# A change to a kernel

A Trainium2 kernel in Tile. Each change is traced through the code before it is run; then its result is given, and at the end why.

## The inputs

The reference program's inputs, by name, type and shape:

~~~text
x: float32 [4, 64, 64, 256]
L0_conv_in_w: float32 [256, 256]
L0_conv_in_b: float32 [256]
L0_conv_out_w: float32 [256, 256]
L0_conv_out_b: float32 [256]
L0_conv_off_w: float32 [256, 144]
L0_conv_off_b: float32 [144]
L0_conv_mask_w: float32 [256, 72]
L0_conv_mask_b: float32 [72]
L0_conv_dw_k: float32 [256, 1, 3, 3]
L0_conv_bn_g: float32 [256]
L0_conv_bn_b: float32 [256]
L0_conv_bn_m: float32 [256]
L0_conv_bn_v: float32 [256]
L1_attn_Wt: float32 [256, 32]
L1_attn_Wx: float32 [32, 256]
L1_attn_bh: float32 [32]
L1_attn_Wa: float32 [32, 1]
L1_attn_ba: float32 [1]
L1_ffn_attention_mask: float32 [8, 1, 1, 4096]
L1_ffn_wr: float32 [256, 1]
L1_ffn_br: float32 [1]
L1_ffn_w1: float32 [256, 1024]
L1_ffn_b1: float32 [1024]
L1_ffn_w2: float32 [1024, 256]
L1_ffn_b2: float32 [256]
~~~

## The kernel

This version passes the check below. Parts that the changes do not touch are left out, as marked.

~~~python
import functools
from contextlib import ExitStack, contextmanager
from types import SimpleNamespace
import concourse.bass as bass
import concourse.tile as tile
from concourse import mybir
from concourse._compat import with_exitstack
from concourse.masks import make_identity
F32 = mybir.dt.float32
I32 = mybir.dt.int32
AF = mybir.ActivationFunctionType
ALU = mybir.AluOpType
AX = mybir.AxisListType
PSUM = bass.MemoryType.PSUM
P = 128
NB, H, W, C = 4, 64, 64, 256
L = H * W
NT = L // P
CC = C // P
G, K2 = 8, 9
GP = G * K2
CG = C // G
GH = G // CC
PITCH = 66
MP = 68
NPOS = MP * MP
SLAB = 8
WIN = 5
ND = WIN * WIN
CH = 1024
STEPS = 440
U = 32
QB = 512
NQ = L // QB
PVB = 8
REACH = 40.0
KH = 2048
FF = 1024
NSEL = L // 2 - 1
NSORT = L // 2
@with_exitstack
def layers_kernel(ctx: ExitStack, tc: tile.TileContext, a, out: bass.AP):
# ... lines 43 to 47 left out
    def scratch(name, shape, dtype=F32):
        return [nc.dram_tensor(f"{name}{n}", shape, dtype, kind="Internal").ap() for n in range(NB)]
    xp_d = scratch("xp", [CC, P, MP * MP])
    tab_d = scratch("tab", [NPOS * G, 2 * CG])
    raw_d = scratch("raw", [L, 3 * GP])
    wt_d = scratch("wt", [CC, GH * ND, L])
    t_d = scratch("t", [L + P, C])
# ... lines 55 to 57 left out
    const = ctx.enter_context(tc.tile_pool(name="const", bufs=1))
    def load_const(pool, name, shape, src):
        t = pool.tile(shape, F32, name=name)
        nc.sync.dma_start(out=t, in_=src)
        return t
    def load_columns(pool, name, src):
        n = src.shape[0] // P
        return load_const(pool, name, [P, n, 1], src.rearrange("(k p o) -> p k o", p=P, o=1))
    def load_rows(pool, name, src):
        return load_const(pool, name, [P, src.shape[0]], src.partition_broadcast(P))
    ident = const.tile([P, P], F32, name="ident")
    make_identity(nc, ident)
    perm = const.tile([P, CG, GH], F32, name="perm")
    nc.vector.tensor_copy(perm, ident.rearrange("p (g e) -> p e g", g=GH))
    permf = perm.rearrange("p e g -> p (e g)")
    eps5 = const.tile([P, 1], F32, name="eps5")
    nc.vector.memset(eps5, 1e-5)
    one_c = const.tile([P, 1], F32, name="one_c")
    nc.vector.memset(one_c, 1.0)
    large = const.tile([P, NB], I32, name="large")
    wide = const.tile([1, NB], I32, name="wide")
    omax = const.tile([P, NB, NT], F32, name="omax")
    tmv = const.tile([P, NT, 2], F32, name="tmv")
    wr = load_rows(const, "wr", a["L1_ffn_wr"].rearrange("d o -> (d o)"))
    br = load_rows(const, "br", a["L1_ffn_br"])
    txy = const.tile([P, 2, GP], F32, name="txy")
    gi = const.tile([P, GP], F32, name="gi")
    with tc.tile_pool(name="iot", bufs=1) as iot:
        it = iot.tile([P, 3, GP], I32, name="it")
# ... lines 87 to 91 left out
    def inv_std(pool, var, n, tag):
        r = pool.tile([P, n], F32, tag=tag, name=tag)
        nc.scalar.activation(r, var, AF.Sqrt, bias=eps5)
        nc.vector.reciprocal(r, r)
        return r
    cb = ctx.enter_context(tc.tile_pool(name="cb", bufs=1))
    outw = load_const(cb, "outw", [P, CC, C], a["L0_conv_out_w"].rearrange("(k p) f -> p k f", p=P))
    outwp = cb.tile([P, CC, C], F32, name="outwp")
    outb = load_rows(cb, "outb", a["L0_conv_out_b"])
    ba = load_rows(cb, "ba", a["L1_attn_ba"])
    wqk = cb.tile([P, CC, 4, U], F32, name="wqk")
    bqk = cb.tile([P, 1], F32, name="bqk")
    wa2 = cb.tile([P, 1], F32, name="wa2")
    nc.sync.dma_start(out=wqk[:, :, 0, :], in_=a["L1_attn_Wt"].rearrange("(k p) u -> p k u", p=P))
    nc.vector.memset(bqk, 0.0)
    nc.vector.memset(wa2, 0.0)
    for j in range(2):
        nc.sync.dma_start(out=bqk[U * j : U * j + U], in_=a["L1_attn_bh"].rearrange("(u o) -> u o", o=1))
        nc.sync.dma_start(out=wa2[U * j : U * j + U], in_=a["L1_attn_Wa"])
    nc.vector.tensor_scalar(bqk[U : 2 * U], bqk[U : 2 * U], -1.0, None, ALU.mult)
    nc.vector.tensor_scalar(wa2[U : 2 * U], wa2[U : 2 * U], -1.0, None, ALU.mult)
    war = load_rows(cb, "war", a["L1_attn_Wa"].rearrange("u o -> (u o)"))
    top = cb.tile([P, 1], F32, name="top")
    nshift = cb.tile([P, 1], F32, name="nshift")
# ... lines 116 to 119 left out
    sel = cb.tile([P, 2, P], F32, name="sel")
    csel = cb.tile([P, 2], F32, name="csel")
    with tc.tile_pool(name="selp", bufs=1) as sp, tc.tile_pool(name="ps_c", bufs=2, space=PSUM) as ps_c:
        wxr = load_const(sp, "wxr", [U, C], a["L1_attn_Wx"])
        for k in range(CC):
            pw = ps_c.tile([P, C], F32, tag="pw", name="pow")
            nc.tensor.matmul(pw, permf, outw[:, k, :], start=True, stop=True)
            nc.vector.tensor_copy(outwp[:, k, :], pw)
            px = ps_c.tile([P, U], F32, tag="pw", name="px")
# ... lines 129 to 132 left out
        ip = sp.tile([P, 2], I32, name="ip")
        fp = sp.tile([P, 2], F32, name="fp")
# ... lines 135 to 138 left out
        grp = sp.tile([P, 4], F32, name="grp")
        bit = sp.tile([P, P], I32, name="bit")
        bitf = sp.tile([P, P], F32, name="bitf")
        acc = sp.tile([P, P], F32, name="acc")
        for blk, (size, first, count) in enumerate(((5, 0, 4), (6, 20, 2))):
# ... lines 144 to 150 left out
            )
            nc.vector.memset(acc, 0.0)
            for b in range(size):
                nc.gpsimd.iota(
                    bit, pattern=[[0, P >> (b + 1)], [1, 2], [0, 1 << b]], base=0, channel_multiplier=0
                )
                nc.vector.tensor_copy(bitf, bit)
                nc.vector.tensor_scalar(grp[:, 3:4], grp[:, 2:3], float(b), 2.0, ALU.is_equal, ALU.mult)
                nc.vector.tensor_scalar(bitf, bitf, fp[:, 0:1], grp[:, 3:4], ALU.is_equal, ALU.mult)
                nc.vector.tensor_add(acc, acc, bitf)
            nc.gpsimd.iota(bit, pattern=[[1, count], [0, P // count]], base=0, channel_multiplier=0)
            nc.vector.tensor_copy(bitf, bit)
            nc.vector.tensor_scalar(bitf, bitf, grp[:, 1:2], None, ALU.is_equal)
            nc.vector.tensor_mul(sel[:, blk], acc, bitf)
            pc = ps_c.tile([P, 1], F32, tag="pw", name="pc")
            nc.tensor.matmul(pc, sel[: 2 * U, blk], wa2[: 2 * U], start=True, stop=True)
            nc.vector.tensor_scalar(csel[:, blk : blk + 1], pc, 0.5, None, ALU.mult)
    below = cb.tile([P, P], F32, name="below")
    nc.gpsimd.memset(below, 1.0)
    nc.gpsimd.affine_select(
        out=below, in_=below, compare_op=ALU.is_gt, fill=0.0, base=0, pattern=[[1, P]], channel_multiplier=-1
    )
    ones = cb.tile([P, P], F32, name="ones")
    nc.vector.memset(ones, 1.0)
    tok = cb.tile([P, NT, 2], F32, name="tok")
    slotr = cb.tile([P, P], F32, name="slotr")
    spare = cb.tile([P, 1], F32, name="spare")
    part = cb.tile([P, 1], I32, name="part")
    nibble = cb.tile([P, 15], I32, name="nibble")
    nc.gpsimd.iota(nibble, pattern=[[1, 15]], base=1, channel_multiplier=0)
    with tc.tile_pool(name="iot2", bufs=1) as iot:
        it = iot.tile([P, NT], I32, name="it2")
        nc.gpsimd.iota(it, pattern=[[P, NT]], base=0, channel_multiplier=1)
        nc.vector.memset(tok, 1.0)
        nc.vector.tensor_copy(tok[:, :, 0], it)
        it3 = iot.tile([P, P], I32, name="it3")
        nc.gpsimd.iota(it3, pattern=[[1, P]], base=0, channel_multiplier=0)
        nc.vector.tensor_copy(slotr, it3)
        nc.gpsimd.iota(part, pattern=[[0, 1]], base=0, channel_multiplier=1)
        nc.vector.tensor_copy(spare, part)
        nc.vector.tensor_scalar(spare, spare, float(L), None, ALU.add)
    def rows(i):
        return slice(i * P, (i + 1) * P)
    S = SimpleNamespace(bank=True, wants=False, gather=True, left=0, tables=[], listing=True)
    def bank_taken():
        S.wants = not S.bank
        return S.wants
    @contextmanager
    def scope(*pools):
        with ExitStack() as st:
            for name, bufs, psum in pools:
                kw = {"space": PSUM} if psum else {}
                setattr(S, name, st.enter_context(tc.tile_pool(name=name, bufs=bufs, **kw)))
            yield
            for name, _, _ in pools:
                delattr(S, name)
    keep = tc.keep_in_program_order
    in_order = mybir.DependencyInfo(mybir.DependencyClass.Sync, mybir.DependencyReason.DATA)
    class Pinned:
        def __init__(self, engine):
            self.engine = engine
        def __getattr__(self, name):
            op = getattr(self.engine, name)
            return lambda *args, **kw: keep(op(*args, **kw))
    pinned = Pinned(nc.vector)
    def offsets_and_weights(images, slab, rows_bufs):
        vec, pe = pinned, Pinned(nc.tensor)
        ca = S.a_one
        inw = load_const(ca, "inw", [P, CC, C], a["L0_conv_in_w"].rearrange("(k p) f -> p k f", p=P))
        inwp = ca.tile([P, CC, CC, CG, GH], F32, name="inwp")
        for k in range(CC):
            nc.vector.tensor_copy(inwp[:, k], inw[:, k].rearrange("p (f g e) -> p f e g", f=CC, g=GH))
        inb = load_columns(ca, "inb", a["L0_conv_in_b"])
        inbp = ca.tile([P, CC], F32, name="inbp")
        pb = S.a_t.tile([P, CC], F32, tag="pt", name="pb")
        nc.tensor.matmul(pb, permf, inb.rearrange("p k o -> p (k o)"), start=True, stop=True)
        nc.vector.tensor_copy(inbp, pb)
        womr = ca.tile([P, CC, 2 * GP], F32, name="womr")
        nc.sync.dma_start(out=womr, in_=a["L0_conv_off_w"].rearrange("(k p) f -> p k f", p=P))
        wom = ca.tile([P, CC, 3 * GP], F32, name="wom")
        nc.sync.dma_start(out=wom[:, :, 2 * GP :], in_=a["L0_conv_mask_w"].rearrange("(k p) f -> p k f", p=P))
        for k in range(CC):
            nc.vector.tensor_copy(
                wom[:, k, : 2 * GP].rearrange("p (o s) -> p o s", o=2),
                womr[:, k].rearrange("p (s o) -> p o s", o=2),
            )
        ombr = load_rows(ca, "ombr", a["L0_conv_off_b"])
        omb = ca.tile([P, 1, 3 * GP], F32, name="omb")
        nc.sync.dma_start(out=omb[:, 0, 2 * GP :], in_=a["L0_conv_mask_b"].partition_broadcast(P))
        nc.vector.tensor_copy(
            omb[:, 0, : 2 * GP].rearrange("p (o s) -> p o s", o=2), ombr.rearrange("p (s o) -> p o s", o=2)
        )
        dwk = load_const(ca, "dwk", [P, CC, K2], a["L0_conv_dw_k"].rearrange("(k p) o i j -> p k (o i j)", p=P))
        bng = load_columns(ca, "bng", a["L0_conv_bn_g"])
        bnb = load_columns(ca, "bnb", a["L0_conv_bn_b"])
        bnm = load_columns(ca, "bnm", a["L0_conv_bn_m"])
        bnv = load_columns(ca, "bnv", a["L0_conv_bn_v"])
        bns = inv_std(ca, bnv.rearrange("p k o -> p (k o)"), CC, "bns")
        nc.vector.tensor_mul(bns, bns, bng.rearrange("p k o -> p (k o)"))
        bnsh = ca.tile([P, CC], F32, name="bnsh")
        nc.vector.tensor_mul(bnsh, bns, bnm.rearrange("p k o -> p (k o)"))
        nc.vector.tensor_sub(bnsh, bnb.rearrange("p k o -> p (k o)"), bnsh)
        gavg = ca.tile([P, P // 8, 8], F32, name="gavg")
        nc.gpsimd.memset(gavg, 0.125)
        for base, sign in ((0, 1), (7, -1)):
            nc.gpsimd.affine_select(
                out=gavg, in_=gavg, compare_op=ALU.is_ge, fill=0.0, base=base,
                pattern=[[-8 * sign, P // 8], [0, 8]], channel_multiplier=sign,
            )
        xps = [ca.tile([P, CC, 16 * MP + 1], F32, name=f"xp{i}") for i in range(rows_bufs)]
        for xp in xps:
            nc.gpsimd.memset(xp, 0.0)
        diag = ca.tile([P, CC, K2, P], F32, name="diag")
        for k in (1, 0):
            for tap in range(K2):
                nc.vector.tensor_scalar(diag[:, k, tap], ident, dwk[:, k, tap : tap + 1], None, ALU.mult)
        def front(n):
            xn = S.a_xn.tile([P, CC, PITCH, PITCH], F32, tag="xn", name="xn")
            xns[n] = xn
            for k in range(CC):
                for e in (0, PITCH - 1):
                    nc.gpsimd.memset(xn[:, k, e, :], 0.0)
                    nc.gpsimd.memset(xn[:, k, :, e : e + 1], 0.0)
            st = S.a_sm.tile([P, CC, 8, 6], F32, tag="st", name="st")
            mv = S.a_sm.tile([P, CC, 2], F32, tag="mv", name="mv")
            gm = S.a_sm.tile([P, CC], F32, tag="gm", name="gm")
            gv = S.a_sm.tile([P, CC], F32, tag="gv", name="gv")
            gavgf = gavg.rearrange("p a b -> p (a b)")
            xts, ptfs, pgs = {}, {}, []
            def load(s):
                xts[s] = S.a_ld.tile([P, 4, C], F32, tag="xt", name="xt")
                nc.sync.dma_start(
                    out=xts[s], in_=x_d[n, s * 512 : (s + 1) * 512].rearrange("(t p) c -> p t c", p=P)
                )
            def turned(s):
                if s == 0:
                    load(0)
                    load(1)
                xt = xts.pop(s)
                ptfs[s] = []
                for k in range(CC):
                    pt = S.a_t.tile([P, 4, P], F32, tag="pt", name="pt")
                    for t in range(4):
                        pe.transpose(pt[:, t, :], xt[:, t, k * P : (k + 1) * P], ident)
                    ptf = pt.rearrange("p t q -> p (t q)")
                    nc.scalar.copy(
                        xn[:, k, 1 + 8 * s : 9 + 8 * s, 1 : 1 + W],
                        ptf.rearrange("p (r w) -> p r w", w=W),
                    )
                    ptfs[s].append(ptf)
                if s + 2 < 8:
                    load(s + 2)
            def counted(s):
                for k, ptf in enumerate(ptfs.pop(s)):
                    vec.bn_stats(st[:, k, s, :], ptf)
            def of_group(src):
                pgs.append(S.a_t.tile([P, CC], F32, tag="pt", name="pg"))
                pe.matmul(pgs[-1], gavgf, src, start=True, stop=True)
            def means():
                for k in range(CC):
                    vec.bn_aggr(mv[:, k, :], st[:, k].rearrange("p s f -> p (s f)"))
            def variances():
                vec.tensor_copy(gm, pgs[0])
                vec.tensor_sub(gv, mv[:, :, 0], gm)
                vec.tensor_mul(gv, gv, gv)
                vec.tensor_add(gv, gv, mv[:, :, 1])
            def normalised():
                gr = inv_std(S.a_sm, pgs[1], CC, "gr")
                vec.scalar_tensor_tensor(gm, gm, -1.0, gr, ALU.mult, ALU.mult)
                for k in range(CC):
                    inner = xn[:, k, 1 : 1 + H, 1 : 1 + W]
                    nc.scalar.activation(
                        inner, inner, AF.Identity, bias=gm[:, k : k + 1], scale=gr[:, k : k + 1]
                    )
# ... lines 325 to 339 left out
        def image(at):
# ... lines 341 to 343 left out
            def projection(s):
                xp = xps[s % len(xps)]
                for h in range(2):
                    for f in range(CC):
                        pm = S.a_m.tile([P, 8, W], F32, tag="pm", name="pm")
# ... lines 349 to 362 left out
                for o in range(0, 16 * MP, P):
# ... lines 364 to 366 left out
                    pt = S.a_t.tile([P, 2, CC, P], F32, tag="pt", name="ptc")
                    tb = S.a_ld.tile([P, CC, GH, 2, CG], F32, tag="tb", name="tb")
                    for c in range(2):
                        for f in range(CC):
                            pe.transpose(pt[:m, c, f, :], xp[:, f, o + c : o + c + m], ident)
                        nc.scalar.copy(tb[:m, :, :, c, :], pt[:m, c].rearrange("p f (e g) -> p f g e", g=GH))
                    nc.scalar.dma_start(out=tabw[q0 + o : q0 + o + m], in_=tb[:m].rearrange("p f g c e -> p (f g c e)"))
            x1s, raws, w5s = {}, {}, {}
            def convolution(s):
                x1 = S.a_wk.tile([P, CC, slab * P], F32, tag="x1", name="x1")
                x1s[s] = x1
                r0 = 2 * slab * s
                for k in range(CC):
                    if k == 0 and not at:
                        acc = x1[:, 0].rearrange("p (r w) -> p r w", w=W)
                        for tap in range(K2):
                            src = xn[:, 0, r0 + tap // 3 : r0 + tap // 3 + 2 * slab, tap % 3 : tap % 3 + W]
                            if tap == 0:
                                vec.tensor_scalar(acc, src, dwk[:, 0, 0:1], None, ALU.mult)
                            else:
                                vec.scalar_tensor_tensor(
                                    acc, src, dwk[:, 0, tap : tap + 1], acc, ALU.mult, ALU.add
                                )
                        nc.scalar.activation(x1[:, 0], x1[:, 0], AF.Silu, bias=bnsh[:, 0:1], scale=bns[:, 0:1])
                        continue
                    for o in range(0, slab * P, 512):
                        pc = S.a_m.tile([P, 8, W], F32, tag="pm", name="pc")
                        for tap in range(K2):
                            r = r0 + o // W + tap // 3
                            pe.matmul(
                                pc, diag[:, k, tap], xn[:, k, r : r + 8, tap % 3 : tap % 3 + W],
                                start=(tap == 0), stop=(tap == K2 - 1),
                            )
                        nc.scalar.activation(
                            x1[:, k, o : o + 512], pc.rearrange("p r w -> p (r w)"), AF.Silu,
                            bias=bnsh[:, k : k + 1], scale=bns[:, k : k + 1],
                        )
            def taps(s):
                x1 = x1s.pop(s)
                raw = S.a_wk.tile([P, slab, 3 * GP], F32, tag="raw", name="raw")
                for t in range(0, slab, 2):
                    po = S.a_m.tile([P, 2, 3 * GP], F32, tag="pm", name="po")
                    for j in range(2):
                        for k in range(CC):
                            pe.matmul(
                                po[:, j, :], x1[:, k, (t + j) * P : (t + j + 1) * P], wom[:, k, :],
                                start=(k == 0), stop=(k == CC - 1),
                            )
                    vec.tensor_tensor(
                        raw[:, t : t + 2, :], po, omb.to_broadcast([P, 2, 3 * GP]), ALU.add
                    )
                m3 = raw[:, :, 2 * GP :].rearrange("p t (g k) -> p t g k", k=K2)
                red = S.a_sm.tile([P, slab, G, 1], F32, tag="red", name="red")
                rbc = red.to_broadcast([P, slab, G, K2])
                vec.tensor_reduce(red, m3, AX.X, ALU.max)
                vec.tensor_tensor(m3, m3, rbc, ALU.subtract)
                nc.scalar.activation(m3, m3, AF.Exp)
                raws[s] = raw, m3, red, rbc
            def window(s):
                raw, m3, red, rbc = raws.pop(s)
                vec.tensor_reduce(red, m3, AX.X, ALU.add)
                vec.reciprocal(red, red)
                vec.tensor_tensor(m3, m3, rbc, ALU.mult)
                nc.sync.dma_start(
                    out=raw_d[n][s * slab * P : (s + 1) * slab * P].rearrange("(t p) j -> p t j", p=P), in_=raw
                )
                off = raw[:, :, : 2 * GP]
                hat = S.a_w1p.tile([P, 3, slab, 2 * GP], F32, tag="hat", name="hat")
                nc.scalar.activation(hat[:, 0], off, AF.Relu, scale=-1.0)
                nc.scalar.activation(hat[:, 2], off, AF.Relu)
                nc.scalar.activation(hat[:, 1], off, AF.Abs)
                vec.tensor_reduce(omax[:, n, s * slab : (s + 1) * slab], hat[:, 1], AX.X, ALU.max)
                yield
                nc.scalar.activation(hat[:, 1], hat[:, 1], AF.Identity, scale=-1.0, bias=one_c)
                w5 = S.a_wk.tile([P, slab * G, WIN, WIN], F32, tag="w5", name="w5")
                w5s[s] = w5
                vec.memset(w5, 0.0)
                for ey in range(3):
                    my = S.a_w1p.tile([P, slab, GP], F32, tag="my", name="my")
                    vec.tensor_mul(my, raw[:, :, 2 * GP :], hat[:, ey, :, GP:])
                    for ex in range(3):
                        mxy = S.a_w1p.tile([P, slab, GP], F32, tag="mxy", name="mxy")
                        vec.tensor_mul(mxy, my, hat[:, ex, :, :GP])
                        blk = w5[:, :, ex : ex + 3, ey : ey + 3]
                        vec.tensor_tensor(
                            blk, blk, mxy.rearrange("p t (g i j) -> p (t g) i j", i=3, j=3), ALU.add
                        )
                    yield
            def turn(s):
                w5 = w5s.pop(s)
                w5t = w5.rearrange("p (t f g) i j -> p t f (g i j)", t=slab, f=CC)
                for t in range(0, slab, 4):
                    for f in range(CC):
                        pt = S.a_t.tile([P, 4, P], F32, tag="pt", name="ptw")
                        for j in range(4):
                            pe.transpose(pt[: GH * ND, j, :], w5t[:, t + j, f, :], ident)
                        wT = S.a_ld.tile([P, 512], F32, tag="wT", name="wT")
                        nc.scalar.copy(wT[: GH * ND], pt[: GH * ND].rearrange("p t q -> p (t q)"))
                        o = (s * slab + t) * P
                        nc.scalar.dma_start(out=wt_d[n][f, :, o : o + 512], in_=wT[: GH * ND])
            return SimpleNamespace(
                projection=projection, convolution=convolution, taps=taps, window=window, turn=turn
            )
        ns = NT // slab
        nothing = (lambda: None,) * 4
        after, last = {}, None
        ahead = image(0)
        ahead.convolution(0)
        for i in range(len(images) * ns):
            at, s = divmod(i, ns)
            if s == 0:
                cur = ahead
                after = front(images[at + 1]) if at + 1 < len(images) else {}
            one, two, three, four = after.get(s, nothing)
            cur.taps(s)
            one()
            if s + 1 < ns:
                cur.convolution(s + 1)
            elif at + 1 < len(images):
                ahead = image(at + 1)
                ahead.convolution(0)
            if i >= ns // 2:
                yield i
            window = cur.window(s)
            three()
            next(window)
            if i >= ns // 2:
                yield i
            two()
            if s % 2 == 0:
                rows16 = cur.projection(s // 2)
                next(rows16)
            else:
                next(rows16, None)
            if last:
                last[0].turn(last[1])
            last = cur, s
            for _ in range(3):
                next(window)
                if i >= ns // 2:
                    yield i
            four()
        last[0].turn(last[1])
    def positions(fl, vec):
        pp = S.ps_m.tile([P, 2, NT], F32, tag="pm", name="pp")
        nc.tensor.matmul(pp[:, 0, :], below, fl, start=True, stop=True)
        nc.tensor.matmul(pp[:, 1, :], ones, fl, start=True, stop=True)
        before = [S.two.tile([P, NT], F32, tag=f"bf{i}", name=f"bf{i}") for i in range(2)]
        vec.tensor_copy(before[0], pp[:, 1, :])
        for i in range(5):
            w = 1 << i
            vec.tensor_copy(before[1][:, :w], before[0][:, :w])
            vec.tensor_add(before[1][:, w:], before[0][:, w:], before[0][:, : NT - w])
            before.reverse()
        sl = before[1]
        vec.tensor_sub(sl, before[0], pp[:, 1, :])
        vec.tensor_add(sl, sl, pp[:, 0, :])
        return sl, before[0][:, NT - 1 :]
    def list_tokens(n):
        while bank_taken():
            yield
        fl = S.two.tile([P, NT], F32, tag="fl", name="fl")
        nc.vector.tensor_scalar(fl, omax[:, n, :], 1.0, None, ALU.is_gt)
# ... lines 530 to 534 left out
        pl = S.ps_m.tile([P, 2], F32, tag="pm", name="pl")
        for i in range(NT):
            if i % 2 == 0:
                oh = S.sb.tile([P, 2, P], F32, tag="oh", name="oh")
                nc.vector.tensor_tensor(
                    oh, slotr.rearrange("p (o q) -> p o q", o=1).to_broadcast([P, 2, P]),
                    sl[:, i : i + 2].rearrange("p (t o) -> p t o", o=1).to_broadcast([P, 2, P]), ALU.is_equal,
                )
            nc.tensor.matmul(pl, oh[:, i % 2], tok[:, i, :], start=(i == 0), stop=(i == NT - 1))
        ls = S.two.tile([P, 2], F32, tag="ls", name="ls")
        nc.vector.tensor_copy(ls, pl)
        uf = S.smp.tile([P, 1], F32, tag="uf", name="uf")
# ... lines 547 to 550 left out
    def exact_rows(n, uf, out_rows):
        ui = S.smp.tile([P, 1], I32, tag="ui", name="ui")
        nc.vector.tensor_copy(ui, uf)
        rf = S.smp.tile([P, 1], F32, tag="rf", name="rf")
        nc.vector.tensor_scalar(rf, uf, float(L - 1), None, ALU.min)
        ri = S.smp.tile([P, 4], I32, tag="rii", name="rii")
# ... lines 557 to 561 left out
        hw = S.smp.tile([P, 2], F32, tag="hw", name="hw")
        nc.vector.tensor_copy(hw, ri[:, 2:4])
        rw = S.dn.tile([P, 3 * GP], F32, tag="rw", name="rw")
# ... lines 565 to 568 left out
        xr = S.sb.tile([P, C], F32, tag="xr", name="xre")
# ... lines 570 to 574 left out
        pos = S.dn.tile([P, 2, GP], F32, tag="pos", name="pos")
# ... lines 576 to 581 left out
        ti = S.dn.tile([P, 2, GP], I32, tag="tii", name="tii")
        fl = S.dn.tile([P, 2, GP], F32, tag="flo", name="flo")
        gt = S.dn.tile([P, 2, GP], F32, tag="gtt", name="gtt")
# ... lines 585 to 594 left out
        wg = S.dn.tile([P, GP, 2, 2], F32, tag="wg", name="wg")
# ... lines 596 to 600 left out
        so = S.dn.tile([P, G, CG], F32, tag="so", name="so")
        for g in range(G):
            ga = S.dn.tile([P, K2, 2, 2, CG], F32, tag="ga", name="ga")
# ... lines 604 to 615 left out
            wv = wg[:, g * K2 : (g + 1) * K2].rearrange("p s r (c o) -> p (s r c) o", o=1)
            keep(nc.vector.tensor_tensor(gf, gf, wv.to_broadcast([P, 4 * K2, CG]), ALU.mult))
            for e in (slice(0, CG // 2), slice(CG // 2, CG)):
                yield True
# ... lines 620 to 625 left out
        pt = S.ps_m.tile([P, CC, P], F32, tag="pm", name="pso")
# ... lines 627 to 629 left out
        sT = S.dn.tile([P, CC, P], F32, tag="sT", name="sT")
# ... lines 631 to 634 left out
        pm = S.ps_m.tile([P, C], F32, tag="pm", name="pme")
        for k in range(CC):
            nc.tensor.matmul(pm, sT[:, k, :], outw[:, k, :], start=(k == 0), stop=(k == CC - 1))
        tt = S.dn.tile([P, C], F32, tag="tte", name="tte")
# ... lines 639 to 641 left out
    def put_rows(n, ui, tt):
        nc.gpsimd.indirect_dma_start(
            out=t_d[n], out_offset=bass.IndirectOffsetOnAxis(ap=ui, axis=0), in_=tt, in_offset=None
        )
    def sample_image(n, sums=1):
        S.left = STEPS
# ... lines 648 to 652 left out
        def matmuls(c, ac, i):
            g = c * (CH // P) + i
            xr = S.sb.tile([P, 2, C], F32, tag="xr", name="xr")
            nc.sync.dma_start(out=xr, in_=x_d[n, g * P : (g + 2) * P].rearrange("(t p) c -> p t c", p=P))
            pm = S.ps_m.tile([P, 2, C], F32, tag="pm", name="pmo")
            for j in range(2):
# ... lines 659 to 663 left out
            keep(nc.gpsimd.tensor_add(
                xr, xr, outb.rearrange("p (o c) -> p o c", o=1).to_broadcast([P, 2, C])
            ))
            def add():
                (nc.vector if sums == 1 else pinned).tensor_add(xr, pm, xr)
                nc.sync.dma_start(
                    out=t_d[n][g * P : (g + 2) * P].rearrange("(t p) c -> p t c", p=P), in_=xr
                )
            return add
        late, adds = [], []
        def outputs():
            while adds:
                adds.pop(0)()
            for _ in range(min(2, len(late))):
                adds.append(late.pop(0)())
        for c in range(L // CH):
            ac = S.dn.tile([P, CC, CH], F32, tag="ac", name="ac", bufs=sums)
            for f in range(CC):
                xs = S.dn.tile([P, CH // W + 4, MP], F32, tag="xs2", name="xs2")
                o = c * (CH // W) * MP
                nc.sync.dma_start(
                    out=xs.rearrange("p r w -> p (r w)"), in_=xp_d[n][f, :, o : o + (CH // W + 4) * MP]
                )
                for d in range(ND):
                    wb = S.dn.tile([P, CH], F32, tag="wb", name="wb", bufs=2)
                    nc.sync.dma_start(
                        out=wb, in_=wt_d[n][f, d : GH * ND : ND, c * CH : (c + 1) * CH].partition_broadcast(CG)
                    )
                    src = xs[:, d % WIN : d % WIN + CH // W, d // WIN : d // WIN + W]
                    if d == 0:
                        pr = ac[:, f, :]
                    else:
                        prt = S.dn.tile([P, CH], F32, tag="prd", name="prd")
# ... lines 697 to 734 left out
        S.left = 0
    def sample_any(n):
# ... lines 737 to 739 left out
        ):
            cur = S.two.tile([P, 1], F32, tag="cur", name="cur")
# ... lines 742 to 748 left out
    def normalise(v, mv):
        r = inv_std(S.two, mv[:, :, 1], NT, "lnr")
        for i in range(NT):
            nc.vector.tensor_scalar(
                v[:, i, :C], v[:, i, :C], mv[:, i, 0:1], r[:, i : i + 1], ALU.subtract, ALU.mult
            )
    def row_stats(mv, row, vec=nc.vector):
        st = S.sb.tile([P, 6], F32, tag="st", name="st2")
        vec.bn_stats(st, row)
        vec.bn_aggr(mv, st)
    def load_tokens(v, src):
        for s in range(8):
            nc.sync.dma_start(
                out=v[:, 4 * s : 4 * s + 4, :C],
                in_=src[s * 512 : (s + 1) * 512].rearrange("(t p) c -> p t c", p=P),
            )
    def transpose4(dst, src, vec=nc.vector):
        pt = S.ps_d.tile([P, CC, 512], F32, tag="d", name="ptt")
        for k in range(CC):
            for t in range(4):
                nc.tensor.transpose(pt[:, k, t * P : (t + 1) * P], src[:, t, k * P : (k + 1) * P], ident)
        vec.tensor_copy(dst, pt)
    def attention_prep(n, v, kf, vec):
# ... lines 772 to 774 left out
        mv = S.two.tile([P, NT, 2], F32, tag="mv", name="mv1")
# ... lines 776 to 780 left out
        nm = S.two.tile([P, NT], F32, tag="lnm", name="lnm")
# ... lines 782 to 785 left out
        least = S.two.tile([P, 8], F32, tag="least", name="least")
        pqs, mms, pks = {}, {}, {}
        def units(s):
            vT = S.rp.tile([P, CC, 512], F32, tag="r", name="vT")
            transpose4(vT, v[:, 4 * s : 4 * s + 4, :], vec)
            pqs[s] = S.ps_n.tile([P, 512], F32, tag="n", name="pq")
            for k in range(CC):
                nc.tensor.matmul(
                    pqs[s], wqk[:, k].rearrange("p j u -> p (j u)"), vT[:, k, :],
                    start=(k == 0), stop=(k == CC - 1),
                )
        def below_zero(s):
            mms[s] = S.sb.tile([P, 512], F32, tag="mm", name="mm", bufs=1)
            vec.tensor_scalar(mms[s], pqs.pop(s), bqk, 0.0, ALU.add, ALU.min)
        def products(s):
# ... lines 801 to 803 left out
            pk = S.ps_d.tile([P, 2, 512], F32, tag="d", name="pk")
            for blk in range(2):
                nc.tensor.matmul(pk[:, blk, :], sel[half, blk, :], mm[half], start=True, stop=True)
            S.tables.append(nc.scalar.activation(kf[:, :, o], pk, AF.Exp))
            pks[s] = pk
            half = slice(0, 2 * U)
            pf = S.ps_d.tile([P, 2, 512], F32, tag="d", name="pf")
            for blk in range(2):
                nc.tensor.matmul(pf[:, blk, :], sel[half, blk, :], mm[half], start=True, stop=True)
            qe = S.rp.tile([P, 2, 512], F32, tag="r", name="qe")
            S.tables.append(nc.scalar.activation(qe, pf, AF.Exp))
# ... lines 815 to 827 left out
        ls = S.two.tile([P, 1], F32, tag="lsm", name="lsm")
        vec.tensor_reduce(ls, least, AX.X, ALU.min)
        pl = S.ps_n.tile([1, P], F32, tag="n", name="plm")
        nc.tensor.matmul(pl, ls, ident, start=True, stop=True)
        lo = S.two.tile([1, 2], F32, tag="lo", name="lo")
# ... lines 833 to 837 left out
    def attention(n, v, kf, beside):
        load = keep(nc.scalar.preload_act_table_set("natural_log_exp_and_others"))
        for ins in S.tables[-24:]:
            tc.add_manual_dep(load.ins, ins.ins.name, in_order, reason="table of functions")
        S.tables.clear()
        qs = {}
        def queries(q):
            qf = S.qp.tile([P, 2, 512], F32, tag="qf", name="qf")
            nc.sync.dma_start(out=qf, in_=qf_d[n][:, :, q * QB : (q + 1) * QB])
            qn = S.qp.tile([P, 2, 512], F32, tag="qn", name="qn")
            for blk in range(2):
                keep(nc.gpsimd.tensor_scalar(qn[:, blk, :], qf[:, blk, :], csel[:, blk : blk + 1], None, ALU.mult))
            qs[q] = qf, qn
        def parts(pair):
            if pair < 2:
                return [(0, slice(U * g, U * (g + 1))) for g in (2 * pair, 2 * pair + 1)]
            return [(1, slice(2 * U * g, 2 * U * (g + 1))) for g in range(2)]
        def below_line(b, pair):
            q, kt = divmod(b, NT)
            d = S.ps_d.tile([P, 2, 512], F32, tag="d", name="d")
            for j, (blk, g) in enumerate(parts(pair)):
                keep(nc.tensor.matmul(
                    d[:, j, :], kf[g, blk, rows(kt)], qs[q][0][g, blk, :], start=True, stop=True
                ))
            return d
        def above_line(b, pair):
            q, kt = divmod(b, NT)
            ns = []
            for j, (blk, g) in enumerate(parts(pair)):
                nn = S.ps_n.tile([P, 512], F32, tag="n", name="nn")
                keep(nc.tensor.matmul(nn, kf[g, blk, rows(kt)], qs[q][1][g, blk, :], start=True, stop=True))
                ns.append(nn)
            return ns
        def quotient(r, ns, j):
            keep(nc.vector.tensor_tensor(r[:, j, :], ns[j], r[:, j, :], ALU.mult))
        ets, acc, pend, due, rest, late = {}, {}, [], [], [], [0]
        def weigh(b):
            keep(nc.scalar.activation(ets[b], ets[b], AF.Exp, bias=nshift))
            if b % PVB == PVB - 1:
                pend.extend((b - PVB + 1, j, h) for j in range(4) for h in range(2))
        def gather_values():
# ... lines 879 to 882 left out
            if h == 0:
                pv_t = S.ps_m.tile([P, C + 1], F32, tag="pm", name="pv")
# ... lines 885 to 894 left out
        def hand_over():
# ... lines 896 to 903 left out
            if j == 0 and k0 == 0:
                ac_t = S.ap.tile([P, 4, C + 1], F32, tag="acv", name="acv")
# ... lines 906 to 911 left out
            if k0 == NT - PVB:
                i = 4 * q + j
                tr = S.sb.tile([P, C], F32, tag="tr", name="tr", bufs=4)
                nc.sync.dma_start(out=tr, in_=t_d[n][rows(i)])
                t2 = S.sb.tile([P, C], F32, tag="tt", name="t2", bufs=4)
                def divide():
                    es = S.sb.tile([P, 1], F32, tag="es", name="es")
                    keep(nc.vector.reciprocal(es, ac[:, j, C:]))
                    keep(nc.vector.scalar_tensor_tensor(t2, ac[:, j, :C], es, tr, ALU.mult, ALU.add))
                    nc.sync.dma_start(out=t2_d[n][rows(i)], in_=t2)
                rest.insert(len(rest) - late[0], divide)
                rest.append(lambda: row_stats(tmv[:, i, :], t2, pinned))
# ... lines 924 to 928 left out
        def emit(op, b):
# ... lines 930 to 935 left out
            elif op[0] == "L":
                rs[b, p] = S.rp.tile([P, 2, 512], F32, tag="r", name="r")
# ... lines 938 to 948 left out
            elif op == "sum":
                et = S.ep.tile([P, 512], F32, tag="et", name="et")
# ... lines 951 to 988 left out
        def ready(op, b):
            p = op[1:2]
            for need in needs.get(op, needs.get(op[0], [])):
                if (need.format(p=p), b) not in done:
                    return False
            if op[0] in rings and len(used[op[0]]) >= rings[op[0]][0]:
                size, ends = rings[op[0]]
                return all(end in done for end in ends(*used[op[0]][-size]))
            return True
# ... lines 998 to 1021 left out
    def attention_any(n):
# ... lines 1023 to 1025 left out
        ):
            wt4 = S.one.tile([P, CC, 4, U], F32, name="wt4")
            wx4 = S.one.tile([P, CC, 4, U], F32, name="wx4")
            bh4 = S.one.tile([P, 1], F32, name="bh4")
            wa4 = S.one.tile([P, 1], F32, name="wa4")
            for j in range(4):
                b = slice(U * j, U * (j + 1))
                nc.vector.tensor_copy(wt4[:, :, j, :], wqk[:, :, 0, :])
                nc.vector.tensor_copy(wx4[:, :, j, :], wqk[:, :, 2, :])
                nc.sync.dma_start(out=bh4[b], in_=a["L1_attn_bh"].rearrange("(u o) -> u o", o=1))
                nc.sync.dma_start(out=wa4[b], in_=a["L1_attn_Wa"])
            wsel = S.one.tile([P, 8, U], F32, name="wsel")
            nc.gpsimd.memset(wsel, 1.0)
# ... lines 1039 to 1044 left out
            v = S.one.tile([P, NT, C], F32, name="va")
            load_tokens(v, t_d[n])
            mv = S.two.tile([P, NT, 2], F32, tag="mv", name="mva")
# ... lines 1048 to 1050 left out
            kT = S.one.tile([P, L], F32, name="kT")
            for s in range(8):
                vT = S.two.tile([P, CC, 512], F32, tag="vT", name="vTa")
                transpose4(vT, v[:, 4 * s : 4 * s + 4, :])
                pk = S.ps_m.tile([P, 512], F32, tag="pm", name="pka")
# ... lines 1056 to 1061 left out
            al = S.one.tile([P, L], F32, name="al")
            cur = S.one.tile([P, 1], F32, name="cura")
            nc.vector.tensor_copy(cur, part)
            with tc.For_i(0, NT, 1):
                ui = S.two.tile([P, 1], I32, tag="uia", name="uia")
                nc.vector.tensor_copy(ui, cur)
                nc.vector.tensor_scalar(cur, cur, float(P), None, ALU.add)
                tr = S.sb.tile([P, C], F32, tag="tra", name="tra")
# ... lines 1070 to 1072 left out
                m1 = S.two.tile([P, 2], F32, tag="m1", name="m1")
                row_stats(m1, tr)
                r1 = inv_std(S.two, m1[:, 1:2], 1, "r1")
                vq = S.sb.tile([P, C], F32, tag="vq", name="vq")
                nc.vector.tensor_scalar(vq, tr, m1[:, 0:1], r1, ALU.subtract, ALU.mult)
                pt = S.ps_m.tile([P, CC, P], F32, tag="pm", name="pta")
                for k in range(CC):
                    nc.tensor.transpose(pt[:, k, :], vq[:, rows(k)], ident)
                vqT = S.sb.tile([P, CC, P], F32, tag="vqT", name="vqT")
                nc.vector.tensor_copy(vqT, pt)
                pq = S.ps_m.tile([P, P], F32, tag="pm", name="pqa")
# ... lines 1084 to 1088 left out
                qb = S.sb.tile([P, U], F32, tag="qb", name="qb")
# ... lines 1090 to 1093 left out
                mx = S.sb.tile([P, 8], F32, tag="mx", name="mx")
                for h in range(L // KH):
                    pa = [S.ps_a.tile([P, 512], F32, tag=f"pa{c}", name=f"pa{c}") for c in range(4)]
                    for s in range(8):
                        for cg in range(4):
                            q = 8 * cg + s
                            th = S.thp.tile([P, KH], F32, tag="th", name="th")
# ... lines 1101 to 1114 left out
                nm = S.sb.tile([P, 1], F32, tag="nm", name="nm")
                nc.vector.tensor_reduce(nm, mx, AX.X, ALU.max, negate=True)
                es = S.sb.tile([P, 1], F32, tag="es", name="esa")
                nc.scalar.activation(al, al, AF.Exp, bias=nm, accum_out=es)
                nc.vector.reciprocal(es, es)
                pv = S.ps_a.tile([P, C], F32, tag="pa0", name="pva")
                for b in range(8):
                    pt = S.ps_m.tile([P, 4, P], F32, tag="pm", name="pe")
                    for c in range(4):
                        nc.tensor.transpose(pt[:, c, :], al[:, rows(4 * b + c)], ident)
                    eT = S.sb.tile([P, 4, P], F32, tag="eT", name="eT")
# ... lines 1126 to 1131 left out
                t2 = S.sb.tile([P, C], F32, tag="t2a", name="t2a")
# ... lines 1133 to 1139 left out
    def kth_largest(wa, vec):
        junk = S.one.tile([P, 15, NT], F32, name="kjunk")
        def total(part, n):
            pc = S.ps_m.tile([P, n], F32, tag="pm", name="pcn")
            nc.tensor.matmul(pc, ones, part, start=True, stop=True)
            return pc
        part = S.two.tile([P, 15], F32, tag="kp", name="kpart")
        vec.tensor_scalar(junk[:, 0, :], wa, 0.0, None, ALU.is_ge, ALU.add, accum_out=part[:, 0:1])
        sg = S.one.tile([P, 3], F32, name="ksg")
# ... lines 1149 to 1151 left out
        x = S.one.tile([P, 1, NT], F32, name="kx")
        vec.tensor_scalar(x[:, 0, :], wa, sg[:, 2:3], None, ALU.mult)
        th = S.one.tile([P, 1], I32, name="kth")
        vec.memset(th, 0)
        for shift in range(28, -1, -4):
            m = 7 if shift == 28 else 15
            cand = S.two.tile([P, 15, 1], I32, tag="kc", name="kcand")
            vec.tensor_scalar(cand[:, :m, 0], nibble[:, :m], shift, None, ALU.logical_shift_left)
            vec.tensor_tensor(cand[:, :m, 0], cand[:, :m, 0], th.to_broadcast([P, m]), ALU.bitwise_or)
            vec.tensor_tensor(
                junk[:, :m], x.to_broadcast([P, m, NT]), cand[:, :m].bitcast(F32).to_broadcast([P, m, NT]), ALU.is_ge
            )
            part = S.two.tile([P, 15], F32, tag="kp", name="kpart")
            vec.tensor_reduce(part[:, :m], junk[:, :m], AX.X, ALU.add)
            fl = S.two.tile([P, 15], F32, tag="kf", name="kflag")
            dg = S.two.tile([P, 1], F32, tag="kd", name="kdigit")
# ... lines 1168 to 1170 left out
            di = S.two.tile([P, 1], I32, tag="ki", name="kdi")
# ... lines 1172 to 1174 left out
        res = S.one.tile([P, 1], F32, name="kres")
        vec.tensor_scalar(res, th.bitcast(F32), sg[:, 2:3], None, ALU.mult)
        return res
    def feed_forward(n, vec):
        v = S.one.tile([P, NT, C + 4], F32, tag="big", name="v2")
# ... lines 1180 to 1182 left out
        b1 = load_columns(S.one, "b1", a["L1_ffn_b1"])
        b2 = load_rows(S.one, "b2", a["L1_ffn_b2"])
        tdot = S.one.tile([P, NT], F32, name="tdot")
        for i in range(NT):
            pr = S.sb.tile([P, C], F32, tag="tte", name="pr")
# ... lines 1188 to 1191 left out
        nm = S.one.tile([P, NT], F32, name="nmf")
        vec.scalar_tensor_tensor(nm, tmv[:, :, 0], -1.0, r, ALU.mult, ALU.mult)
        sw = S.one.tile([P, 1], F32, name="sumwr")
        vec.tensor_reduce(sw, wr, AX.X, ALU.add)
        wa = S.one.tile([P, NT], F32, name="wa")
        part2 = S.one.tile([P, NT], F32, name="part2")
# ... lines 1198 to 1200 left out
        r1 = S.one.tile([P, NT], F32, name="r1f")
# ... lines 1202 to 1205 left out
        gt = S.one.tile([P, NT], F32, name="gtf")
        eq = S.one.tile([P, NT], F32, name="eqf")
        cg = S.one.tile([P, 1], F32, name="cgf")
        vec.tensor_scalar(gt, wa, th, None, ALU.is_gt, ALU.add, accum_out=cg)
        vec.tensor_scalar(eq, wa, th, None, ALU.is_equal)
        pg = S.ps_m.tile([P, 1], F32, tag="pm", name="pgt")
        nc.tensor.matmul(pg, ones, cg, start=True, stop=True)
        need = S.one.tile([P, 1], F32, name="need")
# ... lines 1214 to 1218 left out
        other = S.one.tile([P, NT], F32, name="otherf")
# ... lines 1220 to 1223 left out
        ri = S.one.tile([P, NT], I32, name="rif")
# ... lines 1225 to 1235 left out
        for i in range(NT):
            if i % 2 == 0:
                base = S.sb.tile([P, 2, C], F32, tag="base", name="base", bufs=3)
# ... lines 1239 to 1246 left out
        big = S.one.tile([P, NT * (C + 4)], F32, tag="big", name="big")
# ... lines 1248 to 1250 left out
        def chunk(s):
# ... lines 1252 to 1258 left out
            for ins in put:
                tc.add_manual_dep(get.ins, ins.name, in_order, reason="rows in order")
            si = S.two.tile([P, 4], I32, tag="si", name="si")
# ... lines 1262 to 1266 left out
            xT = S.row.tile([P, CC, 512], F32, tag="vT", name="xT")
# ... lines 1268 to 1276 left out
        for s in range(NSORT // 512):
            xs, vs, si, xT = held.pop(s)
            for f in range(FF // P):
                ph = S.ps_m.tile([P, 512], F32, tag="pm", name="ph")
# ... lines 1281 to 1284 left out
            for t in range(4):
                py = S.ps_m.tile([P, C], F32, tag="pm", name="py")
# ... lines 1287 to 1301 left out
    with scope(("one", 1, 0)):
        zm = S.one.tile([P, 2 * G * 2 * CG], F32, name="zm")
# ... lines 1304 to 1312 left out
    with scope(
        ("a_one", 1, 0), ("a_xn", 2, 0), ("a_ld", 2, 0), ("a_wk", 2, 0), ("a_w1p", 1, 0), ("a_sm", 2, 0),
        ("smp", 2, 0), ("two", 2, 0), ("sb", 2, 0), ("dn", 1, 0), ("a_t", 3, 1), ("a_m", 3, 1), ("ps_m", 2, 1),
    ):
        slabs = NT * 2 // SLAB
        S.listing = S.gather = False
# ... lines 1319 to 1327 left out
    for n in range(NB):
        with scope(("att", 1, 0), ("smp", 2, 0), ("dn", 1, 0)):
            v = S.att.tile([P, NT, C + 1], F32, name="v")
            kf = S.att.tile([P, 2, L], F32, name="kf")
# ... lines 1332 to 1363 left out
_INS = [
    "x", "L0_conv_in_w", "L0_conv_in_b", "L0_conv_out_w", "L0_conv_out_b", "L0_conv_off_w",
    "L0_conv_off_b", "L0_conv_mask_w", "L0_conv_mask_b", "L0_conv_dw_k", "L0_conv_bn_g",
    "L0_conv_bn_b", "L0_conv_bn_m", "L0_conv_bn_v", "L1_attn_Wt", "L1_attn_Wx", "L1_attn_bh",
    "L1_attn_Wa", "L1_attn_ba", "L1_ffn_wr", "L1_ffn_br", "L1_ffn_w1", "L1_ffn_b1", "L1_ffn_w2",
    "L1_ffn_b2",
]
_OUTS = [((NB, H, W, C), "float32")]
def kernel(**inputs):
# ... lines 1373 to 1379 left out
    for name in _INS:
        v = _np.ascontiguousarray(inputs[name])
        arrays[f"in_{name}_dram"] = v
        args[name] = nc.dram_tensor(
# ... lines 1384 to 1386 left out
    for i, (shape, dtype) in enumerate(_OUTS):
        dt = _mybir.dt.from_np(_np.dtype(dtype))
        outs.append(nc.dram_tensor(f"out_{i}_dram", shape, dt, kind="ExternalOutput").ap())
# ... lines 1390 to 1394 left out
~~~

## The check

Each version is built for the chip and then run in the instruction-level simulator with its race detector on. The run must end, and the outputs must be finite and agree with the reference within bounds. A version can fail by a data race, a semaphore race, a deadlock, NaN or inf, wrong values, a read of memory that it has not written, or a refusal by the build. The simulator fills memory that was never written with NaN and refuses most reads of bytes that still belong to an earlier tile. Tile gives a tile its slot at its first write; tiles of one tag take their slots in the order in which the code first writes them, while other ready work may be reordered; a deadlock over slots is found when the kernel is built.

## Change 1, to the kernel above

~~~diff
--- before.py
+++ after.py
@@ -441,15 +441,18 @@
                 w5 = S.a_wk.tile([P, slab * G, WIN, WIN], F32, tag="w5", name="w5")
                 w5s[s] = w5
                 vec.memset(w5, 0.0)
+                mask = raw[:, :, 2 * GP :].rearrange("p t (o k) -> p o t k", o=1).to_broadcast([P, 3, slab, GP])
+                my = S.a_w1p.tile([P, 3, slab, GP], F32, tag="my", name="my")
+                vec.tensor_tensor(my, mask, hat[:, :, :, GP:], ALU.mult)
                 for ey in range(3):
-                    my = S.a_w1p.tile([P, slab, GP], F32, tag="my", name="my")
-                    vec.tensor_mul(my, raw[:, :, 2 * GP :], hat[:, ey, :, GP:])
+                    mxy = S.a_w1p.tile([P, 3, slab, GP], F32, tag="mxy", name="mxy")
+                    vec.tensor_tensor(
+                        mxy, my[:, ey : ey + 1].to_broadcast([P, 3, slab, GP]), hat[:, :, :, :GP], ALU.mult
+                    )
                     for ex in range(3):
-                        mxy = S.a_w1p.tile([P, slab, GP], F32, tag="mxy", name="mxy")
-                        vec.tensor_mul(mxy, my, hat[:, ex, :, :GP])
                         blk = w5[:, :, ex : ex + 3, ey : ey + 3]
                         vec.tensor_tensor(
-                            blk, blk, mxy.rearrange("p t (g i j) -> p (t g) i j", i=3, j=3), ALU.add
+                            blk, blk, mxy[:, ex].rearrange("p t (g i j) -> p (t g) i j", i=3, j=3), ALU.add
                         )
                     yield
             def turn(s):
~~~

### Trace

1. The diff has one hunk, in `window(s)`, with four edits.
- It adds `mask`, a view of `raw[:, :, 2*GP:]` broadcast to [P, 3, slab, GP].
- `my` (pool `a_w1p`, bufs 1, tag "my") grows from [P, slab, GP] to [P, 3, slab, GP]. One `tensor_tensor` before the `ey` loop writes it.
- `mxy` (same pool, tag "mxy") grows in the same way. It is allocated and written once per `ey`, no longer once per `(ey, ex)`.
- The accumulation into `blk` now reads `mxy[:, ex]`. No PSUM tile and no explicit semaphore is touched.

2. Values. Before the change, my = mask · hat[ey, :, GP:] and mxy = my · hat[ex, :, :GP].
After it, my[:, e] = mask · hat[:, e, :, GP:] for e = 0, 1, 2, and mxy[:, e] = my[:, ey] · hat[:, e, :, :GP].
- ey = 0, ex = 0: mask · hat[0, GP:] · hat[0, :GP], added into w5[:, :, 0:3, 0:3].
- ey = 1, ex = 2: mask · hat[1, GP:] · hat[2, :GP], added into w5[:, :, 2:5, 1:4].
- ey = 2, ex = 2: mask · hat[2, GP:] · hat[2, :GP], added into w5[:, :, 2:5, 2:5].
The factors, their grouping and the order of the nine additions match the old code, so the fp32 results are the same.

3. Writers before readers. Could the hoisted product read an unfinished `hat` or mask? `hat[:, 0]`, `hat[:, 2]` and `hat[:, 1]` are written by three activations over all 2·GP columns. The correction `activation(hat[:, 1], hat[:, 1], AF.Identity, scale=-1.0, bias=one_c)` stands just after the first `yield`, above the new line. The mask is normalised by `vec.tensor_tensor(m3, m3, rbc, ALU.mult)` at the top of `window`. Both precede the new read in program order, and Tile draws the read-after-write waits from that order. `my` and `mxy` are each written whole before any slice is read.

4. Operand forms. With GP = 72 and steps counted in elements, the free dims are:
- `mask`: [0,3], [216,slab], [1,72].
- `hat[:, :, :, GP:]`: [slab·144,3], [144,slab], [1,72].
- broadcast `my`: [0,3], [72,slab], [1,72].
That is three free dims each. The passing `blk` add already carries three, and the largest step, at most 8·144 = 1152, fits the 16-bit step field. All operands are fp32 in SBUF and start at partition 0, so no pair of inputs lies in different quadrants. `mxy[:, ex]` is a contiguous [P, slab, 72] block, so `(t g)` merges: t steps 72 = 8·9. The split `(o k)` with o = 1 followed by `p o t k` yields [P, 1, slab, 72], a plain unit dim for `to_broadcast`.

5. Slots. Can one slot per tag deadlock? `my` is written once per slab and last read by the `mxy` product at ey = 2, so it now lives across two `yield`s. The next `my` is allocated in `window(s+1)`, after `for _ in range(3): next(window)` has issued every reader. `mxy` for ey+1 waits on the three adds of ey, which are earlier instructions on the same pinned vector stream. The yield count stays at 1 + 3 = 4, matching the four `next(window)` calls. No printed code allocates from `a_w1p` outside `window`. No cycle forms.

6. Neighbours on VectorE. The new `my` product follows `vec.memset(w5, 0.0)` and precedes the first `mxy` product, which reads it. Each add reads `mxy` and the overlapping `blk` of the previous add. These same-engine dependencies are Tile's to guard, as tracked accesses on pool tiles. The removed per-trip allocations take away only their own release waits.

7. Space growth. The value of `slab` is passed in left-out lines (1319 to 1327). `slabs = NT * 2 // SLAB` and the `range(0, slab, 4)` loop point to SLAB = 8, with 4 also legal. At slab 8, each tag goes from 8·72·4 = 2304 B to 6912 B, so growth is 2·4608 = 9216 B per partition. At slab 4 it is 4608 B. The Trainium skill, page "SBUF — State Buffer", gives 224 KiB active less 16 KiB scratch, about 208 KiB or 212,992 B. The growth is large enough to require a sum.

8. Sum for the first large scope at slab 8, in bytes per partition, old code.
- `a_xn`: 2·66·66·4 = 34,848, times 2 = 69,696.
- `a_ld`: xt 4096, tb 2048, wT 2048, times 2 = 16,384.
- `a_wk`: x1 8192, raw 6912, w5 6400, times 2 = 43,008.
- `a_w1p`: hat 13,824, my 2304, mxy 2304 = 18,432.
- `a_sm`: st 384, red 256 and four small tiles, about 1,540 for two buffers.
- `a_one`: inw 2048, inwp 2048, womr 1152, wom 1728, ombr 576, omb 864, gavg 512, diag 9216, small tiles about 330, and 8712 per `xp`. That is about 27,200 with `rows_bufs` 1 and 35,900 with 2.
- `const`: ident 512, perm 512, omax 512, tmv 256, wr 1024, txy 576, gi 288 and small tiles, about 3,850.
- `cb`: outw 2048, outwp 2048, outb 1024, wqk 1024, sel 1024, below 512, ones 512, tok 256, slotr 512 and small tiles, about 9,400.
The subtotal is about 189,500 with one `xp` and 198,200 with two.

9. The same scope opens `smp`, `two`, `sb` and `dn`, which the sampling and listing code uses, and the `yield i` points allow interleaving. Printed `dn` tiles of `sample_image`: ac 8192 per buffer, xs2 20·68·4 = 5440, wb 2·4096 = 8192, prd 4096, total 25,920. `sb` adds xr 2·2048 = 4096. If `sample_image` runs here with slab 8, the old total would be 189,500 + 30,000 = 219,500, above 212,992. The old code passes, so that combination conflicts with the limit. Either slab is 4 in this scope or the sampling tiles are not all allocated here.

10. Resolving step 9. The scope has 2·NT/SLAB = 8 as `slabs`. With `ns = NT // slab`, 8 equals `ns` for slab 4 or two images at slab 8. In the driver, `cur.projection(s // 2)` covers 16 padded rows per two slabs. With slab 4, a slab is 8 rows, ns = 8, and four projections cover 64 rows. With slab 8, ns = 4 gives only two projections, 32 rows. The `after.get(s, ...)` stages of `front` also handle 8 loads of 512 tokens. This favours slab 4, though `front` and `projection` are partly left out.

11. Sum at slab 4. `a_wk` halves to 21,504 and `a_w1p` to 9,216, saving 30,720. The subtotal is about 158,600 with one `xp` and 167,300 with two. Adding the 30,000 of sampling gives 188,600 or 197,300. A second `ac` buffer (`sums` = 2) gives 196,800 or 205,500. With the growth of 4,608 the printed worst case is about 210,100, which is about 2,700 B under the limit. `two`, `smp`, `oh` (2048) and any `exact_rows` tiles in `dn` (ga 4608, rw 864, wg 1152 and others) would come on top. `S.listing = S.gather = False` suggests these are off at least at the start. The deciding lines are left out, so the total cannot be closed in bytes.

12. Weighing. Arithmetic, write-before-read order, operand forms and slot order all close on printed lines. The one open fault is a refusal for SBUF space, possible only if this scope already sits within 4,608 B of the limit. The printed tiles fit in every slab-4 combination summed. The riskiest new access is the hoisted read of `hat[:, :, :, GP:]`, closed by the `AF.Identity` activation on `hat[:, 1]` that precedes it. The forecast is a pass, with a space refusal as the remaining risk.

Verdict before the run: it passes the check (chance of passing: 70 in 100).

### Result

The version was refused by the build.

~~~text
ValueError: Not enough space for pool "dn" with 45.03125 kb per partition, max_allocated=0 in MemoryType.SB. There was 41.375 kb per partition left
  Pool allocated at kernel.py:203
  line 1394, in kernel: layers_kernel(tc, args, outs[0])
~~~

## Trying a fix

Steps 11 and 12 left this fault open. Pool "dn" needs 45.03125 kb and 41.375 are left, so 3744 B are missing. At slab 4, likely here, widening `my` and `mxy` adds 4608 B. Reusing dead bytes of `hat` and `raw` keeps the wide products and needs no tile.

~~~diff
--- before.py
+++ after.py
@@ -443,8 +443,8 @@
                 vec.memset(w5, 0.0)
                 mask = raw[:, :, 2 * GP :].rearrange("p t (o k) -> p o t k", o=1).to_broadcast([P, 3, slab, GP])
-                my = S.a_w1p.tile([P, 3, slab, GP], F32, tag="my", name="my")
-                vec.tensor_tensor(my, mask, hat[:, :, :, GP:], ALU.mult)
+                my = hat[:, :, :, GP:]
+                vec.tensor_tensor(my, mask, my, ALU.mult)
+                mxy = raw.rearrange("p t j -> p (t j)").rearrange("p (e t j) -> p e t j", e=3, t=slab)
                 for ey in range(3):
-                    mxy = S.a_w1p.tile([P, 3, slab, GP], F32, tag="mxy", name="mxy")
                     vec.tensor_tensor(
                         mxy, my[:, ey : ey + 1].to_broadcast([P, 3, slab, GP]), hat[:, :, :, :GP], ALU.mult
~~~

At slab 4 both removed tiles free 6912 B, against 3744 missing, so "dn" fits. The y half of `hat` is read only by the mask product, and that product is the last reader of the mask. The flat view of `raw` keeps `mxy[:, ex]` contiguous. The new cost is a wait: the first `mxy` write follows the DMA that stores `raw`, an access that Tile tracks. The chained views and that ordering are the small remaining risk. Chance of passing: 88 in 100.

The patched version passed the check.

The pass confirms that the freed room admits `dn` and that values and order hold; the patched version was not run on a chip. It cures the fault and keeps both wide products. It gives up overlap: the first `mxy` write waits for the DMA that stores `raw`. "The y half of `hat` is read only by the mask product" is false: the `omax` reduction and the `AF.Identity` activation read `hat[:, 1]` earlier.

## Why change 1 failed

The rule that decides the case comes from the message: all SBUF pools open at the same time must fit together, each sized for all its tags. `dn` did not grow; it is the last SBUF pool opened in the scope that holds `a_w1p`. The passing kernel was protected only by slack: 4,608 − 3,744 = 864 B at slab 4. Slab 8 is excluded, since step 8's 189,500 B plus `dn` would exceed even 224 KiB.

On a chip. The build refuses this version, so no program exists and nothing reaches a chip.

The trace in hindsight. Step 11 went wrong. It gave "the printed worst case is about 210,100", left the `exact_rows` tiles to "come on top", and discounted them because `S.listing = S.gather = False` "suggests these are off at least at the start". It assumed without checking that tags used later take no room, but `dn` is sized for all its tags.

The printed tags account for the whole pool. `ac` takes 2·8192 (the match implies `sums` = 2), `xs2` 5440, `wb` 8192 and `prd` 4096. The ten `exact_rows` tags are rw 864, pos, tii, flo and gtt 576 each, wg 1152, so 1024, ga 4608, sT 1024 and tte 1024, together 12,000 B. The sum is 46,112 B.

Adding the 12,000 B to the one-`xp`, two-`ac` figure gives 196,800 + 12,000 = 208,800. With `oh` 2048 and about 1,100 for `two` and `smp`, the old code stands near 212,000 against about 212,800, and the growth overflows it. Step 11's closing claim that "the total cannot be closed in bytes" was therefore false for the purpose of the verdict: the printed tiles leave about 900 B, within about 200 B of the true slack.

Step 12's "The printed tiles fit in every slab-4 combination summed" holds only because this combination was never summed.

To carry over. When a change enlarges tiles in a scope whose SBUF sum lands near the limit, add every printed tag, times its buffers, of every SBUF pool open at that time, those of enclosing scopes and the tags of helpers that a flag switches on later included. Compare the remaining slack with the growth.
